# A change to a kernel

A Trainium2 kernel in raw Bass. Each change is traced through the code before it is run; then its result is given, and at the end why.

## The kernel

This version passes the check below.

~~~python
from contextlib import ExitStack
import concourse.bass as bass
from concourse import mybir
ALU = mybir.AluOpType
ACT = mybir.ActivationFunctionType
AX = mybir.AxisListType
F32 = mybir.dt.float32
F16 = mybir.dt.float16
U8 = mybir.dt.uint8
P = 128
EPS = 1e-5
MASKED = -1e30
EXP_ROOM = 64.0
Q_SCALE = 256.0
K_SCALE = 256.0
TINY = 1e-30
class Waits:
    def __init__(self, eng):
        self.eng, self.seen = eng, {}
    def __call__(self, sem, n):
        if n > self.seen.get(sem.name, 0):
            self.eng.wait_ge(sem, n)
            self.seen[sem.name] = n
def xattn_ffn_kernel(nc, x, ctx, mask, W_out, scale, log_C,
                     cn_w1, cn_b1, cn_w2, cn_b2, cn_w3, cn_b3, cn_w4, cn_b4,
                     gc_w1, gc_b1, gc_w2, gc_b2, gc_w3, gc_b3, adaptive_range, out):
    NB, S, E = x.shape
    KEYS = ctx.shape[1]
    H, DH = 16, 16
    TT = S // P
    EK = E // P
    PAIRS = H // 2
    HG = 4
    NG = H // HG
    SLOT = 2 * DH
    M2, M3 = cn_w2.shape[1], cn_w3.shape[1]
    G1, G2 = gc_w1.shape[1], gc_w2.shape[1]
    GROUP = 8
    CB = 4
    CT = CB * S
    HALF = CT // 2
    CYCLES = 3
    NORM_LAG = 3
    LAG = 4
    XR = 16
    NLOAD = 4
    BANK = 512
    NGROUPS = NB // GROUP
    with ExitStack() as stack:
        def sb(name, shape, dt=F32):
            return stack.enter_context(nc.sbuf_tensor(name, shape, dt))
        def sem(name):
            return stack.enter_context(nc.semaphore(name))
        ident = sb("ident", [P, P])
        ident16 = sb("ident16", [P, P], F16)
        ones = sb("ones", [P, P])
        wo_in = sb("wo_in", [P, EK, E])
        wo_t = sb("wo_t", [P, EK, E])
        w1 = sb("w1", [P, EK, E])
        w2 = sb("w2", [P, EK, M2])
        w3 = sb("w3", [P, M3])
        w4col = sb("w4col", [P, 1])
        w4rep = sb("w4rep", [P, 2, P])
        g1 = sb("g1", [P, EK, G1])
        g2 = sb("g2", [P, G2])
        g3col = sb("g3col", [P, 1])
        g3rep = sb("g3rep", [P, P])
        b1 = sb("b1", [P, EK])
        b2 = sb("b2", [P, 1])
        b3 = sb("b3", [P, 1])
        gb1 = sb("gb1", [P, 1])
        gb2 = sb("gb2", [P, 1])
        scal = sb("scal", [P, 8])
        half_b4 = sb("half_b4", [P, 1])
        half_gb3 = sb("half_gb3", [P, 1])
        sign = sb("sign", [P, 1])
        sign_ar = sb("sign_ar", [P, 1])
        cs_tok = sb("cs_tok", [P, 1])
        cs_glob = sb("cs_glob", [P, 1])
        cs_base = sb("cs_base", [P, 1])
        clip = sb("clip", [P, 1])
        shift = sb("shift", [P, 1])
        u_scale = sb("u_scale", [P, 1])
        mask_u8 = sb("mask_u8", [NB, KEYS], U8)
        mask_f = sb("mask_f", [NB, KEYS])
        exp_bias = sb("exp_bias", [KEYS, NB])
        xy = sb("xy", [P, XR, TT * E])
        cbuf = sb("cbuf", [KEYS, NLOAD, E])
        va = sb("va", [KEYS, 3, H, SLOT])
        stats1 = sb("stats1", [P, TT, 6])
        mv1 = sb("mv1", [P, 2, TT, 2])
        rstd1 = sb("rstd1", [P, 2, TT])
        var1 = sb("var1", [P, TT])
        var2 = sb("var2", [P, TT])
        neg_mean1 = sb("neg_mean1", [P, TT])
        neg_mean2 = sb("neg_mean2", [P, TT])
        minus_half = sb("minus_half", [P, TT])
        q_hat = sb("q_hat", [P, TT, E])
        q_hl = sb("q_hl", [P, 2, TT, PAIRS, 2, 2, 2 * DH], F16)
        k_max = sb("k_max", [KEYS, 1])
        k_amax = sb("k_amax", [KEYS, 1])
        k_inv = sb("k_inv", [KEYS, 1])
        t_scale = sb("t_scale", [KEYS, 4, 1])
        k_hat = sb("k_hat", [KEYS, E])
        kz = sb("kz", [KEYS, 2, H, 2, 2, 2 * DH], F16)
        q_st = sb("q_st", [P, 2, PAIRS, S], F16)
        k_st = sb("k_st", [P, 2, H, KEYS], F16)
        probs = sb("probs", [KEYS, 2, H, S])
        o_t = sb("o_t", [P, 2, NG, S])
        inv_sum = sb("inv_sum", [P, TT, H])
        o_tok = sb("o_tok", [P, TT, E])
        of_t = sb("of_t", [P, EK, S])
        stats2 = sb("stats2", [P, TT, 6])
        mv2 = sb("mv2", [P, TT, 2])
        rstd2 = sb("rstd2", [P, TT])
        f_hat = sb("f_hat", [P, TT, E])
        f_t = sb("f_t", [P, EK, GROUP * S])
        f_sum = sb("f_sum", [P, EK, GROUP])
        h1 = sb("h1", [P, 2, EK, CT])
        h2 = sb("h2", [P, 2, CT])
        h3 = sb("h3", [P, 2, HALF])
        coup = sb("coup", [P, 2, CT])
        move = sb("move", [P, EK, CT])
        gh1 = sb("gh1", [P, GROUP])
        gh2 = sb("gh2", [P, GROUP])
        gth = sb("gth", [P, GROUP])
        cs_batch = sb("cs_batch", [P, GROUP])
        ps = stack.enter_context(nc.psum_tensor("ps", [P, 8, BANK], F32))
        ps_flat = ps[:].rearrange("p b n -> p (b n)")
        SCORE_BANKS = ((0, 1), (2, 3))
        PV_BANKS = (4, 5)
        TR_BANK = 6
        X_BANK = 7
        L3_BANKS = (6, 5)
        L4_BANKS = (6, 4)
        def banks(first, n=1):
            return ps_flat[:, first * BANK:(first + n) * BANK]
        s_w = sem("s_w")
        s_mask = sem("s_mask")
        s_ldx = [sem(f"s_ldx{n}") for n in range(NLOAD)]
        s_ldc = [sem(f"s_ldc{n}") for n in range(NLOAD)]
        s_st = [sem(f"s_st{n}") for n in range(XR)]
        s_pool0, s_vec0, s_act0, s_pe0 = sem("s_pool0"), sem("s_vec0"), sem("s_act0"), sem("s_pe0")
        s_va = sem("s_va")
        s_stats = sem("s_stats")
        s_mv = sem("s_mv")
        s_var, s_var2 = sem("s_var"), sem("s_var2")
        s_mean, s_mean2 = sem("s_mean"), sem("s_mean2")
        s_rstd = sem("s_rstd")
        s_qhat = sem("s_qhat")
        s_qhi = sem("s_qhi")
        s_qlo = sem("s_qlo")
        s_qhl, s_kz = sem("s_qhl"), sem("s_kz")
        s_kmax, s_kamax, s_kinv = sem("s_kmax"), sem("s_kamax"), sem("s_kinv")
        s_tsc = sem("s_tsc")
        s_khat, s_khi, s_klo = sem("s_khat"), sem("s_khi"), sem("s_klo")
        s_qtr, s_ktr = sem("s_qtr"), sem("s_ktr")
        s_qst, s_kst = sem("s_qst"), sem("s_kst")
        s_score = sem("s_score")
        s_tanh = sem("s_tanh")
        s_exp = sem("s_exp")
        s_pv = sem("s_pv")
        s_ot = sem("s_ot")
        s_otr = sem("s_otr")
        s_inv = sem("s_inv")
        s_otok = sem("s_otok")
        s_oftr = sem("s_oftr")
        s_oft = sem("s_oft")
        s_proj = sem("s_proj")
        s_y = sem("s_y")
        s_stats2, s_mv2, s_rstd2, s_fhat = sem("s_stats2"), sem("s_mv2"), sem("s_rstd2"), sem("s_fhat")
        s_ftr = sem("s_ftr")
        s_ft = sem("s_ft")
        s_l1 = sem("s_l1")
        s_h1 = sem("s_h1")
        s_l2 = sem("s_l2")
        s_h2 = sem("s_h2")
        s_l3, s_h3 = sem("s_l3"), sem("s_h3")
        s_l4, s_th = sem("s_l4"), sem("s_th")
        s_coup = sem("s_coup")
        s_move = sem("s_move")
        s_upd = sem("s_upd")
        s_glob, s_gact, s_gcs = sem("s_glob"), sem("s_gact"), sem("s_gcs")
        s_back = sem("s_back")
        s_res = sem("s_res")
        n_weights = 0
        block = stack.enter_context(nc.Block())
        def col(ap):
            return ap.rearrange("(p a) -> p a", a=1)
        weight_loads = [
            (wo_in[:], W_out.rearrange("(k p) f -> p k f", p=P)),
            (w1[:], cn_w1.rearrange("(k p) f -> p k f", p=P)),
            (w2[:], cn_w2.rearrange("(k p) f -> p k f", p=P)),
            (w3[:], cn_w3),
            (w4col[0:M3, :], cn_w4), (w4col[M3:P, :], cn_w4),
            (g1[:], gc_w1.rearrange("(k p) f -> p k f", p=P)),
            (g2[:], gc_w2),
            (g3col[0:G2, :], gc_w3),
            (b1[:, 0:1], col(cn_b1[0:P])), (b1[:, 1:2], col(cn_b1[P:E])),
            (b2[:], col(cn_b2)),
            (b3[0:M3, :], col(cn_b3)), (b3[M3:P, :], col(cn_b3)),
            (gb1[:], col(gc_b1)),
            (gb2[0:G2, :], col(gc_b2)),
        ]
        for n, one in enumerate((scale, log_C, cn_b4, gc_b3, adaptive_range)):
            weight_loads.append((scal[:, n:n + 1], one.partition_broadcast(P)))
        n_weights = 16 * len(weight_loads)
        def slots():
            for i in range(-2, NB + LAG + 1):
                yield "attention", i
                done = i - LAG
                if done >= 0 and (done + 1) % GROUP == 0:
                    yield "ffn", done // GROUP
        def passes(g):
            n = g * CYCLES * 2
            for cyc in range(CYCLES):
                yield cyc, n + 2 * cyc, n + 2 * cyc + 1
        @block.sync
        def _(eng):
            wait = Waits(eng)
            eng.dma_start(mask_u8[:], mask.rearrange("b a k -> b (a k)")).then_inc(s_mask, 16)
            def load(b):
                if b >= XR:
                    wait(s_st[b % XR], 16 * (b // XR))
                if b >= NLOAD:
                    wait(s_stats, 2 * (b - NLOAD + 1))
                eng.dma_start(xy[:, b % XR, :], x[b].rearrange("(p t) e -> p (t e)", t=TT)) \
                   .then_inc(s_ldx[b % NLOAD], 16)
                if b >= NLOAD:
                    wait(s_khat, b - NLOAD + 1)
                    wait(s_va, b - NLOAD + 1)
                eng.dma_start(cbuf[:, b % NLOAD, :], ctx[b]).then_inc(s_ldc[b % NLOAD], 16)
            def store(b):
                wait(s_res, b + 1)
                eng.dma_start(out[b].rearrange("(p t) e -> p (t e)", t=TT), xy[:, b % XR, :]) \
                   .then_inc(s_st[b % XR], 16)
            late = []
            for kind, i in slots():
                if kind != "attention":
                    late = list(range(i * GROUP, (i + 1) * GROUP))
                    continue
                for b in late[:2]:
                    store(b)
                late = late[2:]
                if i == -2:
                    load(0)
                    load(1)
                    for dst, src in weight_loads:
                        eng.dma_start(dst, src).then_inc(s_w, 16)
                    load(2)
                elif 0 <= i + 4 < NB and i >= -1:
                    load(i + 4)
            for b in late:
                store(b)
            for n in range(XR):
                eng.wait_ge(s_st[n], 16 * (NB // XR))
        @block.gpsimd
        def _(eng):
            wait = Waits(eng)
            eng.memset(ident[:], 0.0).then_inc(s_pool0, 1)
            eng.memset(sign[:], 1.0).then_inc(s_pool0, 1)
            eng.wait_ge(s_pool0, 2)
            eng.affine_select(out=ident[:], in_=ident[:], compare_op=ALU.not_equal, fill=1.0, base=0,
                              pattern=[[-1, P]], channel_multiplier=1).then_inc(s_pool0, 1)
            eng.affine_select(out=sign[:], in_=sign[:], compare_op=ALU.is_ge, fill=-1.0, base=P // 2 - 1,
                              pattern=[[0, 1]], channel_multiplier=-1).then_inc(s_pool0, 1)
            eng.memset(ones[:], 1.0).then_inc(s_pool0, 1)
            eng.memset(va[:], 1.0).then_inc(s_pool0, 1)
            eng.memset(kz[:], 0.0).then_inc(s_pool0, 1)
            eng.memset(minus_half[:], -0.5).then_inc(s_pool0, 1)
            wait(s_pool0, 8)
            def prepare(b):
                wait(s_mv, 2 * (b + 1))
                if b >= 2:
                    wait(s_qhat, 2 * (b - 1))
                wait(s_rstd, b)
                eng.tensor_scalar(var1[:], mv1[:, b % 2, :, 1], EPS, None, ALU.add).then_inc(s_var, 1)
                wait(s_qhat, 2 * b)
                eng.tensor_scalar(neg_mean1[:], mv1[:, b % 2, :, 0], -1.0, None, ALU.mult).then_inc(s_mean, 1)
                wait(s_var, b + 1)
                eng.tensor_tensor(rstd1[:, b % 2, :], var1[:], minus_half[:], ALU.pow).then_inc(s_rstd, 1)
                wait(s_ldc[b % NLOAD], 16 * (b // NLOAD + 1))
                if b >= 3:
                    wait(s_pv, 2 * (b - 2))
                eng.tensor_scalar(va[:, b % 3, :, 0:DH], cbuf[:, b % NLOAD, :].rearrange("k (h d) -> k h d", d=DH),
                                  1.0, None, ALU.mult).then_inc(s_va, 1)
            def query_hat(b):
                wait(s_rstd, b + 1)
                wait(s_mean, b + 1)
                wait(s_qlo, b)
                for t in range(TT):
                    eng.tensor_scalar(q_hat[:, t, :], xy[:, b % XR, t * E:(t + 1) * E],
                                      neg_mean1[:, t:t + 1], rstd1[:, b % 2, t:t + 1],
                                      ALU.add, ALU.mult).then_inc(s_qhat, 1)
            def key_hat(b):
                wait(s_kinv, b + 1)
                wait(s_klo, b)
                eng.tensor_scalar(k_hat[:], cbuf[:, b % NLOAD, :], k_inv[:, 0:1], K_SCALE, ALU.mult, ALU.mult) \
                   .then_inc(s_khat, 1)
            def norm_2(b):
                wait(s_mv2, 2 * (b + 1))
                wait(s_fhat, 2 * b)
                eng.tensor_scalar(var2[:], mv2[:, :, 1], EPS, None, ALU.add).then_inc(s_var2, 1)
                eng.tensor_scalar(neg_mean2[:], mv2[:, :, 0], -1.0, None, ALU.mult).then_inc(s_mean2, 1)
                wait(s_var2, b + 1)
                eng.tensor_tensor(rstd2[:], var2[:], minus_half[:], ALU.pow).then_inc(s_rstd2, 1)
                wait(s_rstd2, b + 1)
                wait(s_mean2, b + 1)
                wait(s_ftr, b)
                for t in range(TT):
                    eng.tensor_scalar(f_hat[:, t, :], xy[:, b % XR, t * E:(t + 1) * E],
                                      neg_mean2[:, t:t + 1], rstd2[:, t:t + 1], ALU.add, ALU.mult).then_inc(s_fhat, 1)
            for kind, i in slots():
                if kind != "attention":
                    continue
                if 0 <= i - NORM_LAG < NB:
                    norm_2(i - NORM_LAG)
                if i + 2 < NB:
                    prepare(i + 2)
                    query_hat(i + 2)
                    key_hat(i + 2)
        @block.vector
        def _(eng):
            wait = Waits(eng)
            wait(s_pool0, 8)
            eng.tensor_copy(ident16[:], ident[:]).then_inc(s_vec0, 1)
            wait(s_mask, 16)
            eng.tensor_copy(mask_f[:], mask_u8[:]).then_inc(s_vec0, 1)
            def constants():
                wait(s_w, n_weights)
                eng.memset(w4rep[:], 0.0).then_inc(s_vec0, 1)
                eng.tensor_scalar(half_b4[:], scal[:, 2:3], 0.5, None, ALU.mult).then_inc(s_vec0, 1)
                eng.tensor_scalar(half_gb3[:], scal[:, 3:4], 0.5, None, ALU.mult).then_inc(s_vec0, 1)
                eng.tensor_scalar(sign_ar[:], scal[:, 4:5], sign[:, 0:1], None, ALU.mult).then_inc(s_vec0, 1)
                eng.tensor_scalar(cs_base[:], sign[:], 0.1, None, ALU.mult).then_inc(s_vec0, 1)
                eng.tensor_scalar(u_scale[:], scal[:, 0:1], 1.0 / (Q_SCALE * K_SCALE * DH ** 0.5), None, ALU.mult) \
                   .then_inc(s_vec0, 1)
                eng.tensor_scalar(g3rep[0:G2, :], ones[0:G2, :], g3col[0:G2, 0:1], None, ALU.mult).then_inc(s_vec0, 1)
                wait(s_vec0, 9)
                eng.tensor_scalar(w4rep[0:M3, 0, :], ones[0:M3, :], w4col[0:M3, 0:1], None, ALU.mult).then_inc(s_vec0, 1)
                eng.tensor_scalar(w4rep[M3:P, 1, :], ones[M3:P, :], w4col[M3:P, 0:1], None, ALU.mult).then_inc(s_vec0, 1)
                eng.tensor_scalar(cs_tok[:], sign_ar[:], 0.3, None, ALU.mult).then_inc(s_vec0, 1)
                eng.tensor_scalar(cs_glob[:], sign_ar[:], 0.7, None, ALU.mult).then_inc(s_vec0, 1)
                wait(s_act0, 1)
                eng.tensor_scalar(shift[:], clip[:], -EXP_ROOM, 0.0, ALU.add, ALU.max).then_inc(s_vec0, 1)
                wait(s_pe0, 2)
                eng.tensor_copy(wo_t[:].rearrange("p k e -> p (k e)"), banks(X_BANK)).then_inc(s_vec0, 1)
                wait(s_vec0, 15)
                eng.tensor_scalar(exp_bias[:], banks(TR_BANK)[0:KEYS, 0:NB], MASKED, shift[0:KEYS, 0:1],
                                  ALU.mult, ALU.subtract).then_inc(s_vec0, 1)
            def stats(b):
                wait(s_ldx[b % NLOAD], 16 * (b // NLOAD + 1))
                for t in range(TT):
                    wait(s_mv, 2 * b)
                    eng.bn_stats(stats1[:, t, :], xy[:, b % XR, t * E:(t + 1) * E]).then_inc(s_stats, 1)
                if b >= 2:
                    wait(s_rstd, b - 1)
                    wait(s_mean, b - 1)
                for t in range(TT):
                    wait(s_stats, 2 * b + t + 1)
                    eng.bn_aggr(mv1[:, b % 2, t, :], stats1[:, t, :]).then_inc(s_mv, 1)
            def key_max(b):
                wait(s_ldc[b % NLOAD], 16 * (b // NLOAD + 1))
                wait(s_kamax, b)
                eng.tensor_reduce(k_max[:], cbuf[:, b % NLOAD, :], AX.X, ALU.max, apply_absolute_value=True) \
                   .then_inc(s_kmax, 1)
            def key_scale(b):
                wait(s_kmax, b + 1)
                wait(s_tsc, b)
                eng.tensor_scalar(k_amax[:], k_max[:], TINY, None, ALU.max).then_inc(s_kamax, 1)
            def key_inverse(b):
                wait(s_kamax, b + 1)
                wait(s_khat, b)
                eng.reciprocal(k_inv[:], k_amax[:]).then_inc(s_kinv, 1)
                if b >= 4:
                    wait(s_tanh, NG * (b - 3))
                eng.tensor_scalar(t_scale[:, b % 4, :], k_amax[:], u_scale[0:KEYS, 0:1], 1.0, ALU.mult, ALU.mult) \
                   .then_inc(s_tsc, 1)
            HEAD = 4 * 2 * DH
            def kz_heads(b, part):
                z = kz[:, b % 2, 0, part, 0, :]
                return bass.AP(z.tensor, z.offset, [list(z.ap[0]), [2 * HEAD, PAIRS], [HEAD + DH, 2], [1, DH]])
            def key_high(b):
                wait(s_khat, b + 1)
                if b >= 2:
                    wait(s_ktr, 2 * (b - 1))
                eng.tensor_copy(kz_heads(b, 0), k_hat[:].rearrange("k (p j d) -> k p j d", j=2, d=DH)) \
                   .then_inc(s_khi, 1)
            def key_low(b):
                wait(s_khi, b + 1)
                eng.tensor_tensor(kz_heads(b, 1), k_hat[:].rearrange("k (p j d) -> k p j d", j=2, d=DH),
                                  kz_heads(b, 0), ALU.subtract).then_inc(s_klo, 1)
            def key_twice(b):
                wait(s_klo, b + 1)
                eng.tensor_copy(kz[:, b % 2, :, :, 1, :], kz[:, b % 2, :, :, 0, :]).then_inc(s_kz, 1)
            q_pairs = q_hat[:].rearrange("p t (a d) -> p (t a) d", d=2 * DH)
            def q_part(b, part):
                return q_hl[:, b % 2].rearrange("p t a r h d -> p (t a) r h d")[:, :, 0, part, :]
            def query_high(b):
                wait(s_qhat, 2 * (b + 1))
                if b >= 2:
                    wait(s_qtr, 2 * (b - 1))
                eng.tensor_scalar(q_part(b, 0), q_pairs, Q_SCALE, None, ALU.mult).then_inc(s_qhi, 1)
            def query_low(b):
                wait(s_qhi, b + 1)
                eng.scalar_tensor_tensor(q_part(b, 1), q_pairs, Q_SCALE, q_part(b, 0),
                                         ALU.mult, ALU.subtract).then_inc(s_qlo, 1)
            def query_twice(b):
                wait(s_qlo, b + 1)
                both = q_hl[:, b % 2].rearrange("p t a r h d -> p (t a) r (h d)")
                eng.tensor_copy(both[:, :, 1, :], both[:, :, 0, :]).then_inc(s_qhl, 1)
            def q_stack(b, t):
                wait(s_qtr, 2 * b + t + 1)
                if b >= 2:
                    wait(s_score, NG * (b - 1))
                eng.tensor_copy(q_st[:, b % 2, :, t * P:(t + 1) * P],
                                banks(TR_BANK).bitcast(F16).rearrange("p (a q) -> p a q", q=P)).then_inc(s_qst, 1)
            def k_stack(b, n):
                wait(s_ktr, 2 * b + n + 1)
                if b >= 2:
                    wait(s_score, NG * (b - 1))
                eng.tensor_copy(k_st[:, b % 2, n * PAIRS:(n + 1) * PAIRS, :],
                                banks(TR_BANK).bitcast(F16)[:, 0:PAIRS * KEYS].rearrange("p (a q) -> p a q", q=KEYS)) \
                   .then_inc(s_kst, 1)
            def divide(b):
                for t in range(TT):
                    heads = banks(PV_BANKS[t]).rearrange("p (h s) -> p h s", s=SLOT)
                    wait(s_otr, 2 * b + t + 1)
                    wait(s_otok, 2 * (b - 1) + t + 1)
                    eng.reciprocal(inv_sum[:, t, :], heads[:, :, DH]).then_inc(s_inv, 1)
                for t in range(TT):
                    heads = banks(PV_BANKS[t]).rearrange("p (h s) -> p h s", s=SLOT)
                    wait(s_inv, 2 * b + t + 1)
                    wait(s_oftr, b)
                    eng.tensor_tensor(o_tok[:, t, :].rearrange("p (h d) -> p h d", d=DH), heads[:, :, 0:DH],
                                      inv_sum[:, t, :].unsqueeze(2).to_broadcast([P, H, DH]), ALU.mult) \
                       .then_inc(s_otok, 1)
            def attn_features(b):
                wait(s_oftr, b + 1)
                wait(s_proj, b)
                eng.tensor_copy(of_t[:].rearrange("p k q -> p (k q)"), banks(X_BANK)).then_inc(s_oft, 1)
            def residual(b):
                wait(s_proj, b + 1)
                eng.tensor_tensor(xy[:, b % XR, :], xy[:, b % XR, :], banks(X_BANK), ALU.add).then_inc(s_y, 1)
            def stats_2(b):
                wait(s_y, b + 1)
                wait(s_mv2, 2 * b)
                for t in range(TT):
                    eng.bn_stats(stats2[:, t, :], xy[:, b % XR, t * E:(t + 1) * E]).then_inc(s_stats2, 1)
                wait(s_rstd2, b)
                wait(s_mean2, b)
                for t in range(TT):
                    wait(s_stats2, 2 * b + t + 1)
                    eng.bn_aggr(mv2[:, t, :], stats2[:, t, :]).then_inc(s_mv2, 1)
            def update(g, chunk, n):
                wait(s_gcs, g + 1)
                for half in range(2):
                    turn = 2 * n + half
                    wait(s_th, turn + 1)
                    for b in range(half * CB // 2, (half + 1) * CB // 2):
                        c = coup[:, chunk, b * S:(b + 1) * S]
                        eng.tensor_scalar(c, c, cs_tok[:, 0:1], cs_batch[:, chunk * CB + b:chunk * CB + b + 1],
                                          ALU.mult, ALU.add).then_inc(s_coup, 1)
                    wait(s_coup, (turn + 1) * CB // 2)
                    if turn >= 2:
                        wait(s_upd, EK * (turn - 1))
                    tok = slice(chunk * CT + half * HALF, chunk * CT + (half + 1) * HALF)
                    here = slice(half * HALF, (half + 1) * HALF)
                    for k in range(EK):
                        eng.tensor_tensor(move[:, k, here], f_t[:, 1 - k, tok], coup[:, chunk, here], ALU.mult) \
                           .then_inc(s_move, 1)
                    for k in range(EK):
                        wait(s_move, EK * (turn + 1))
                        eng.tensor_tensor(f_t[:, k, tok], f_t[:, k, tok], move[:, k, here],
                                          (ALU.add, ALU.subtract)[k]).then_inc(s_upd, 1)
            def results(b):
                wait(s_back, b + 1)
                eng.tensor_tensor(xy[:, b % XR, :], xy[:, b % XR, :], banks(PV_BANKS[b % 2]), ALU.add) \
                   .then_inc(s_res, 1)
            late = []
            for kind, i in slots():
                if kind == "attention":
                    new, nxt, old, last = i + 2, i + 1, i - 2, i - NORM_LAG
                    fresh, ahead, past, normed = new < NB, 0 <= nxt < NB, 0 <= old < NB, 0 <= last < NB
                    if normed:
                        residual(last)
                        stats_2(last)
                    for b in late[:2]:
                        results(b)
                    late = late[2:]
                    if ahead:
                        q_stack(nxt, 0)
                    if past:
                        divide(old)
                    if fresh:
                        stats(new)
                    if i == -2:
                        constants()
                    if ahead:
                        q_stack(nxt, 1)
                    if fresh:
                        key_max(new)
                        key_scale(new)
                        key_inverse(new)
                    if ahead:
                        k_stack(nxt, 0)
                    if past:
                        attn_features(old)
                    if fresh:
                        query_high(new)
                        key_high(new)
                    if ahead:
                        k_stack(nxt, 1)
                    if fresh:
                        query_low(new)
                        key_low(new)
                        query_twice(new)
                        key_twice(new)
                else:
                    for cyc, na, nb in passes(i):
                        if cyc == 0:
                            wait(s_gact, 3 * (i + 1))
                            eng.tensor_scalar(cs_batch[:], gth[:], cs_glob[:, 0:1], cs_base[:, 0:1],
                                              ALU.mult, ALU.add).then_inc(s_gcs, 1)
                            wait(s_gcs, i + 1)
                        update(i, 0, na)
                        update(i, 1, nb)
                    late = list(range(i * GROUP, (i + 1) * GROUP))
            for b in late:
                results(b)
        @block.scalar
        def _(eng):
            wait = Waits(eng)
            wait(s_w, n_weights)
            eng.activation(clip[:], scal[:, 1:2], ACT.Exp).then_inc(s_act0, 1)
            def tanh(b, n):
                wait(s_score, NG * b + n + 1)
                wait(s_tsc, b + 1)
                if b >= 2:
                    wait(s_pv, 2 * (b - 2) + n // 2 + 1)
                first = SCORE_BANKS[n % 2][0]
                eng.activation(probs[:, b % 2, n * HG:(n + 1) * HG, :].rearrange("k h q -> k (h q)"),
                               banks(first, 2)[0:KEYS, :], ACT.Tanh, scale=t_scale[:, b % 4, :]).then_inc(s_tanh, 1)
            def exp(b, n):
                wait(s_tanh, NG * b + 2 * n + 2)
                p = probs[:, b % 2, 2 * n * HG:2 * (n + 1) * HG, :].rearrange("k h q -> k (h q)")
                eng.activation(p, p, ACT.Exp, scale=clip[0:KEYS, 0:1], bias=exp_bias[:, b:b + 1]).then_inc(s_exp, 1)
            def attn_out(b, n):
                wait(s_pv, 2 * b + n + 1)
                if b >= 2:
                    wait(s_otr, 2 * (b - 1))
                eng.activation(o_t[:, b % 2, 2 * n:2 * n + 2, :].rearrange("p c q -> p (c q)"),
                               banks(PV_BANKS[n]), ACT.Copy).then_inc(s_ot, 1)
            def features(b):
                wait(s_ftr, b + 1)
                if b >= GROUP:
                    g = b // GROUP
                    wait(s_back, b - GROUP + 1)
                    wait(s_glob, 3 * g)
                at = b % GROUP
                for k in range(EK):
                    eng.activation(f_t[:, k, at * S:(at + 1) * S], banks(X_BANK)[:, k * S:(k + 1) * S],
                                   ACT.Identity, accum_out=f_sum[:, k, at:at + 1]).then_inc(s_ft, 1)
            def gelu1(n, chunk):
                if n >= 2:
                    wait(s_l2, 2 * (n - 1))
                for m in range(EK):
                    wait(s_l1, 2 * n + m + 1)
                    eng.activation(h1[:, chunk, m, :], banks(SCORE_BANKS[m][0], 2), ACT.Gelu, bias=b1[:, m:m + 1]) \
                       .then_inc(s_h1, 1)
            def gelu2(n, chunk, half):
                wait(s_l2, 2 * n + half + 1)
                if n >= 2:
                    wait(s_l3, n - 1)
                eng.activation(h2[:, chunk, half * HALF:(half + 1) * HALF], banks(PV_BANKS[half]), ACT.Gelu,
                               bias=b2[:, 0:1]).then_inc(s_h2, 1)
            def gelu3(n, chunk):
                wait(s_l3, n + 1)
                if n >= 2:
                    wait(s_l4, 2 * (n - 1))
                eng.activation(h3[:, chunk, :], banks(L3_BANKS[chunk]), ACT.Gelu, bias=b3[:, 0:1]).then_inc(s_h3, 1)
            def token_tanh(n, chunk, half):
                wait(s_l4, 2 * n + half + 1)
                if n >= 2:
                    wait(s_move, EK * (2 * (n - 2) + half + 1))
                eng.activation(coup[:, chunk, half * HALF:(half + 1) * HALF], banks(L4_BANKS[half]), ACT.Tanh,
                               scale=0.5, bias=half_b4[:, 0:1]).then_inc(s_th, 1)
            wait(s_vec0, 16)
            for kind, i in slots():
                if kind == "attention":
                    on, past = 0 <= i < NB, 0 <= i - 1 < NB
                    if on:
                        tanh(i, 0)
                        tanh(i, 1)
                        exp(i, 0)
                    if 0 <= i - LAG < NB:
                        features(i - LAG)
                    if past:
                        attn_out(i - 1, 1)
                    if on:
                        tanh(i, 2)
                        tanh(i, 3)
                        exp(i, 1)
                        attn_out(i, 0)
                else:
                    glob = banks(TR_BANK)
                    for cyc, na, nb in passes(i):
                        gelu1(na, 0)
                        if cyc == 0:
                            wait(s_glob, 3 * i + 1)
                            eng.activation(gh1[:], glob[:, 0:GROUP], ACT.Gelu, bias=gb1[:, 0:1], scale=1.0 / S) \
                               .then_inc(s_gact, 1)
                        gelu1(nb, 1)
                        if cyc == 0:
                            wait(s_glob, 3 * i + 2)
                            eng.activation(gh2[0:G2, :], glob[0:G2, GROUP:2 * GROUP], ACT.Gelu, bias=gb2[0:G2, 0:1]) \
                               .then_inc(s_gact, 1)
                        gelu2(na, 0, 0)
                        gelu2(na, 0, 1)
                        if cyc == 0:
                            wait(s_glob, 3 * i + 3)
                            if i:
                                wait(s_gcs, i)
                            eng.activation(gth[:], glob[:, 2 * GROUP:3 * GROUP], ACT.Tanh, scale=0.5,
                                           bias=half_gb3[:, 0:1]).then_inc(s_gact, 1)
                        gelu2(nb, 1, 0)
                        gelu3(na, 0)
                        gelu2(nb, 1, 1)
                        token_tanh(na, 0, 0)
                        token_tanh(na, 0, 1)
                        gelu3(nb, 1)
                        token_tanh(nb, 1, 0)
                        token_tanh(nb, 1, 1)
        @block.tensor
        def _(eng):
            wait = Waits(eng)
            reader = {}
            def claim(*which):
                for bank in which:
                    if bank in reader:
                        wait(*reader[bank])
            def read_by(s, n, *which):
                for bank in which:
                    reader[bank] = (s, n)
            wait(s_pool0, 4)
            wait(s_w, n_weights)
            for k in range(EK):
                for m in range(EK):
                    last = eng.transpose(banks(X_BANK)[:, k * E + m * P:k * E + (m + 1) * P],
                                         wo_in[:, m, k * P:(k + 1) * P], ident[:])
            last.then_inc(s_pe0, 1)
            wait(s_vec0, 2)
            eng.transpose(banks(TR_BANK)[0:KEYS, 0:NB], mask_f[:], ident[0:NB, 0:NB]).then_inc(s_pe0, 1)
            read_by(s_vec0, 16, X_BANK, TR_BANK)
            def query_stack(b, t):
                wait(s_qhl, b + 1)
                claim(TR_BANK)
                dst = banks(TR_BANK).bitcast(F16)
                for pair in range(PAIRS):
                    last = eng.transpose(dst[:, pair * P:(pair + 1) * P],
                                         q_hl[:, b % 2, t, pair].rearrange("p r h d -> p (r h d)"), ident16[:])
                last.then_inc(s_qtr, 1)
                read_by(s_qst, 2 * b + t + 1, TR_BANK)
            def key_stack(b, n):
                wait(s_kz, b + 1)
                claim(TR_BANK)
                dst = banks(TR_BANK).bitcast(F16)
                for j in range(PAIRS):
                    last = eng.transpose(dst[:, j * KEYS:(j + 1) * KEYS],
                                         kz[:, b % 2, n * PAIRS + j].rearrange("k h r d -> k (h r d)"),
                                         ident16[0:KEYS, 0:KEYS])
                last.then_inc(s_ktr, 1)
                read_by(s_kst, 2 * b + n + 1, TR_BANK)
            def scores(b, n):
                wait(s_qst, 2 * (b + 1))
                wait(s_kst, 2 * b + n // 2 + 1)
                pair_of_banks = SCORE_BANKS[n % 2]
                claim(*pair_of_banks)
                for j in range(HG):
                    h = n * HG + j
                    last = eng.matmul(banks(pair_of_banks[0], 2)[0:KEYS, j * S:(j + 1) * S],
                                      k_st[:, b % 2, h, :], q_st[:, b % 2, h // 2, :], start=True, stop=True)
                last.then_inc(s_score, 1)
                read_by(s_tanh, NG * b + n + 1, *pair_of_banks)
            def weighted_values(b, n):
                wait(s_exp, 2 * b + n + 1)
                wait(s_va, b + 1)
                claim(PV_BANKS[n])
                for c in (2 * n, 2 * n + 1):
                    for j in range(HG):
                        h = c * HG + j
                        last = eng.matmul(banks(PV_BANKS[n])[j * SLOT:(j + 1) * SLOT, (c % 2) * S:(c % 2 + 1) * S],
                                          va[:, b % 3, h, :], probs[:, b % 2, h, :], start=True, stop=True,
                                          tile_position=(0, j * SLOT))
                last.then_inc(s_pv, 1)
                read_by(s_ot, 2 * b + n + 1, PV_BANKS[n])
            def attn_to_tokens(b):
                wait(s_ot, 2 * (b + 1))
                for t in range(TT):
                    claim(PV_BANKS[t])
                    for c in range(NG):
                        last = eng.transpose(banks(PV_BANKS[t])[:, c * P:(c + 1) * P],
                                             o_t[:, b % 2, c, t * P:(t + 1) * P], ident[:])
                    last.then_inc(s_otr, 1)
                    read_by(s_otok, 2 * b + t + 1, PV_BANKS[t])
            def attn_to_features(b):
                wait(s_otok, 2 * (b + 1))
                claim(X_BANK)
                for k in range(EK):
                    for t in range(TT):
                        last = eng.transpose(banks(X_BANK)[:, k * S + t * P:k * S + (t + 1) * P],
                                             o_tok[:, t, k * P:(k + 1) * P], ident[:])
                last.then_inc(s_oftr, 1)
                read_by(s_oft, b + 1, X_BANK)
            def project(b):
                wait(s_oft, b + 1)
                claim(X_BANK)
                for t in range(TT):
                    for k in range(EK):
                        last = eng.matmul(banks(X_BANK)[:, t * E:(t + 1) * E], of_t[:, k, t * P:(t + 1) * P],
                                          wo_t[:, k, :], start=(k == 0), stop=(k == EK - 1))
                last.then_inc(s_proj, 1)
                read_by(s_y, b + 1, X_BANK)
            def norm_to_features(b):
                wait(s_fhat, 2 * (b + 1))
                claim(X_BANK)
                for k in range(EK):
                    for t in range(TT):
                        last = eng.transpose(banks(X_BANK)[:, k * S + t * P:k * S + (t + 1) * P],
                                             f_hat[:, t, k * P:(k + 1) * P], ident[:])
                last.then_inc(s_ftr, 1)
                read_by(s_ft, 2 * (b + 1), X_BANK)
            def layer1(g, n, chunk):
                if n < 2 * CYCLES * g + 2:
                    wait(s_ft, 2 * (g * GROUP + (chunk + 1) * CB))
                for m in range(EK):
                    claim(*SCORE_BANKS[m])
                for half in range(2):
                    if n >= 2 * CYCLES * g + 2:
                        wait(s_upd, EK * (2 * (n - 2) + half + 1))
                    tok = chunk * CT + half * HALF
                    for m in range(EK):
                        for k in range(EK):
                            last = eng.matmul(banks(SCORE_BANKS[m][half]), w1[:, k, m * P:(m + 1) * P],
                                              f_t[:, k, tok:tok + HALF], start=(k == 0), stop=(k == EK - 1))
                        if half:
                            last.then_inc(s_l1, 1)
                for m in range(EK):
                    read_by(s_h1, 2 * n + m + 1, *SCORE_BANKS[m])
            def layer2(n, chunk, half):
                wait(s_h1, 2 * (n + 1))
                claim(PV_BANKS[half])
                for k in range(EK):
                    last = eng.matmul(banks(PV_BANKS[half]), w2[:, k, :], h1[:, chunk, k, half * HALF:(half + 1) * HALF],
                                      start=(k == 0), stop=(k == EK - 1))
                last.then_inc(s_l2, 1)
                read_by(s_h2, 2 * n + half + 1, PV_BANKS[half])
            def layer3(n, chunk):
                wait(s_h2, 2 * (n + 1))
                claim(L3_BANKS[chunk])
                for half in range(2):
                    last = eng.matmul(banks(L3_BANKS[chunk])[half * M3:(half + 1) * M3, :], w3[:],
                                      h2[:, chunk, half * HALF:(half + 1) * HALF], start=True, stop=True,
                                      tile_position=(0, half * M3))
                last.then_inc(s_l3, 1)
                read_by(s_h3, n + 1, L3_BANKS[chunk])
            def layer4(n, chunk):
                wait(s_h3, n + 1)
                for half in range(2):
                    claim(L4_BANKS[half])
                    eng.matmul(banks(L4_BANKS[half]), w4rep[:, half, :], h3[:, chunk, :], start=True, stop=True) \
                       .then_inc(s_l4, 1)
                    read_by(s_th, 2 * n + half + 1, L4_BANKS[half])
            def global_net(g, layer):
                dst = banks(TR_BANK)
                if layer == 0:
                    wait(s_ft, 2 * (g + 1) * GROUP)
                    claim(TR_BANK)
                    for k in range(EK):
                        last = eng.matmul(dst[:, 0:GROUP], g1[:, k, :], f_sum[:, k, :], start=(k == 0), stop=(k == EK - 1))
                else:
                    wait(s_gact, 3 * g + layer)
                    if layer == 1:
                        last = eng.matmul(dst[0:G2, GROUP:2 * GROUP], g2[:], gh1[:], start=True, stop=True)
                    else:
                        last = eng.matmul(dst[:, 2 * GROUP:3 * GROUP], g3rep[0:G2, :], gh2[0:G2, :],
                                          start=True, stop=True)
                last.then_inc(s_glob, 1)
                read_by(s_gact, 3 * g + layer + 1, TR_BANK)
            def to_tokens(b, n):
                wait(s_upd, EK * (2 * n + (b % CB) // (CB // 2) + 1))
                bank, at = PV_BANKS[b % 2], b % GROUP
                claim(bank)
                for t in range(TT):
                    for k in range(EK):
                        last = eng.transpose(banks(bank)[:, t * E + k * P:t * E + (k + 1) * P],
                                             f_t[:, k, at * S + t * P:at * S + (t + 1) * P], ident[:])
                last.then_inc(s_back, 1)
                read_by(s_res, b + 1, bank)
            late = []
            for kind, i in slots():
                if kind == "attention":
                    nxt, done, old = i + 1, i - 1, i - 2
                    on, ahead, past, older = 0 <= i < NB, 0 <= nxt < NB, 0 <= done < NB, 0 <= old < NB
                    if on:
                        scores(i, 0)
                        scores(i, 1)
                    for b, n in late[:2]:
                        to_tokens(b, n)
                    late = late[2:]
                    if ahead:
                        query_stack(nxt, 0)
                    if 0 <= i - LAG < NB:
                        norm_to_features(i - LAG)
                    if older:
                        attn_to_tokens(old)
                    if ahead:
                        query_stack(nxt, 1)
                    if past:
                        weighted_values(done, 1)
                    if on:
                        scores(i, 2)
                        scores(i, 3)
                    if ahead:
                        key_stack(nxt, 0)
                    if older:
                        attn_to_features(old)
                    if on:
                        weighted_values(i, 0)
                    if ahead:
                        key_stack(nxt, 1)
                    if older:
                        project(old)
                else:
                    for cyc, na, nb in passes(i):
                        layer1(i, na, 0)
                        if cyc == 0:
                            global_net(i, 0)
                        layer1(i, nb, 1)
                        if cyc == 0:
                            global_net(i, 1)
                        layer2(na, 0, 0)
                        layer2(na, 0, 1)
                        if cyc == 0:
                            global_net(i, 2)
                        layer2(nb, 1, 0)
                        layer3(na, 0)
                        layer2(nb, 1, 1)
                        layer4(na, 0)
                        layer3(nb, 1)
                        layer4(nb, 1)
                    first = i * GROUP
                    late = [(first + k, na if k < CB else nb) for k in range(GROUP)]
            for b, n in late:
                to_tokens(b, n)
_INS = ['x', 'ctx_1024', 'mask_Bx1xS2_bk0', 'L0_xattn_W_out', 'L0_xattn_scale', 'L0_xattn_log_C',
        'L0_ffn_cn_w1', 'L0_ffn_cn_b1', 'L0_ffn_cn_w2', 'L0_ffn_cn_b2', 'L0_ffn_cn_w3', 'L0_ffn_cn_b3',
        'L0_ffn_cn_w4', 'L0_ffn_cn_b4', 'L0_ffn_gc_w1', 'L0_ffn_gc_b1', 'L0_ffn_gc_w2', 'L0_ffn_gc_b2',
        'L0_ffn_gc_w3', 'L0_ffn_gc_b3', 'L0_ffn_adaptive_range']
def kernel(**inputs):
    import numpy as _np
    import concourse.bacc as _bacc
    from concourse import mybir as _mybir
    from concourse.bass_utils import run_bass_kernel_spmd as _run
    nc = _bacc.Bacc("TRN2", target_bir_lowering=False, num_devices=1)
    arrays, args = {}, []
    for name in _INS:
        a = _np.ascontiguousarray(inputs[name])
        a = a.reshape(a.shape or (1,))
        arrays[f"in_{name}_dram"] = a
        args.append(nc.dram_tensor(f"in_{name}_dram", a.shape, _mybir.dt.from_np(a.dtype), kind="ExternalInput").ap())
    shape = tuple(inputs['x'].shape)
    args.append(nc.dram_tensor("out_0_dram", shape, _mybir.dt.float32, kind="ExternalOutput").ap())
    xattn_ffn_kernel(nc, *args)
    r = _run(nc, [arrays], core_ids=[0])
    return r.results[0]["out_0_dram"]
~~~

## The check

Each version is built for the chip and then run in the instruction-level simulator with its race detector on. The run must end, and the outputs must be finite and agree with the reference within bounds. A version can fail by a data race, a semaphore race, a deadlock, NaN or inf, wrong values, a read of memory that it has not written, or a refusal by the build. The simulator fills memory that was never written with NaN and refuses most reads of bytes that still belong to an earlier tile. The race detector takes semaphore waits and drains, with what follows from them, as order. Queue order serves between TensorE's matmuls and transposes, except in the row-tile case below; on another engine it does not order a compute instruction's write after an earlier compute instruction's read, whatever the distance. It also counts as data races, when nothing orders them, two engines on one PSUM bank and 32-partition quadrant, reads included; two matmuls from different row tiles of one tiling mode into one bank and quadrant; and two Pool instructions in which different Q7 cores both read or both write the same 16 partitions, the cores being counted from each operand's start partition. A wait on an engine's compute instruction covers its earlier compute instructions. Most reads of SBUF or PSUM bytes last written under another tensor's name are refused, padding included.

## Change 1, to the kernel above

~~~diff
--- before.py
+++ after.py
@@ -310,12 +310,18 @@
                 for t in range(TT):
                     eng.tensor_scalar(f_hat[:, t, :], xy[:, b % XR, t * E:(t + 1) * E],
                                       neg_mean2[:, t:t + 1], rstd2[:, t:t + 1], ALU.add, ALU.mult).then_inc(s_fhat, 1)
+            early = None
             for kind, i in slots():
-                if kind != "attention":
+                if kind == "ffn":
+                    i = early = i * GROUP + GROUP + LAG
+                    if i + 2 < NB:
+                        prepare(i + 2)
+                        query_hat(i + 2)
+                        key_hat(i + 2)
                     continue
                 if 0 <= i - NORM_LAG < NB:
                     norm_2(i - NORM_LAG)
-                if i + 2 < NB:
+                if i + 2 < NB and i != early:
                     prepare(i + 2)
                     query_hat(i + 2)
                     key_hat(i + 2)
@@ -452,39 +458,34 @@
                 for t in range(TT):
                     wait(s_stats2, 2 * b + t + 1)
                     eng.bn_aggr(mv2[:, t, :], stats2[:, t, :]).then_inc(s_mv2, 1)
-            def update(g, chunk, n):
-                wait(s_gcs, g + 1)
-                for half in range(2):
-                    turn = 2 * n + half
-                    wait(s_th, turn + 1)
-                    for b in range(half * CB // 2, (half + 1) * CB // 2):
-                        c = coup[:, chunk, b * S:(b + 1) * S]
-                        eng.tensor_scalar(c, c, cs_tok[:, 0:1], cs_batch[:, chunk * CB + b:chunk * CB + b + 1],
-                                          ALU.mult, ALU.add).then_inc(s_coup, 1)
-                    wait(s_coup, (turn + 1) * CB // 2)
-                    if turn >= 2:
-                        wait(s_upd, EK * (turn - 1))
-                    tok = slice(chunk * CT + half * HALF, chunk * CT + (half + 1) * HALF)
-                    here = slice(half * HALF, (half + 1) * HALF)
-                    for k in range(EK):
-                        eng.tensor_tensor(move[:, k, here], f_t[:, 1 - k, tok], coup[:, chunk, here], ALU.mult) \
-                           .then_inc(s_move, 1)
-                    for k in range(EK):
-                        wait(s_move, EK * (turn + 1))
-                        eng.tensor_tensor(f_t[:, k, tok], f_t[:, k, tok], move[:, k, here],
-                                          (ALU.add, ALU.subtract)[k]).then_inc(s_upd, 1)
+            def update(n, chunk, half):
+                turn = 2 * n + half
+                wait(s_coup, (turn + 1) * CB // 2)
+                if turn >= 2:
+                    wait(s_upd, EK * (turn - 1))
+                tok = slice(chunk * CT + half * HALF, chunk * CT + (half + 1) * HALF)
+                here = slice(half * HALF, (half + 1) * HALF)
+                for k in range(EK):
+                    eng.tensor_tensor(move[:, k, here], f_t[:, 1 - k, tok], coup[:, chunk, here], ALU.mult) \
+                       .then_inc(s_move, 1)
+                for k in range(EK):
+                    wait(s_move, EK * (turn + 1))
+                    eng.tensor_tensor(f_t[:, k, tok], f_t[:, k, tok], move[:, k, here],
+                                      (ALU.add, ALU.subtract)[k]).then_inc(s_upd, 1)
             def results(b):
                 wait(s_back, b + 1)
                 eng.tensor_tensor(xy[:, b % XR, :], xy[:, b % XR, :], banks(PV_BANKS[b % 2]), ALU.add) \
                    .then_inc(s_res, 1)
-            late = []
+            def second_norm(b):
+                residual(b)
+                stats_2(b)
+            late, rest, early = [], None, None
             for kind, i in slots():
                 if kind == "attention":
                     new, nxt, old, last = i + 2, i + 1, i - 2, i - NORM_LAG
-                    fresh, ahead, past, normed = new < NB, 0 <= nxt < NB, 0 <= old < NB, 0 <= last < NB
-                    if normed:
-                        residual(last)
-                        stats_2(last)
+                    fresh, ahead, past = new < NB and i != early, 0 <= nxt < NB, 0 <= old < NB
+                    if 0 <= last < NB and i != early:
+                        second_norm(last)
                     for b in late[:2]:
                         results(b)
                     late = late[2:]
@@ -498,6 +499,9 @@
                         constants()
                     if ahead:
                         q_stack(nxt, 1)
+                    if rest is not None:
+                        update(rest, 1, 1)
+                        rest = None
                     if fresh:
                         key_max(new)
                         key_scale(new)
@@ -517,14 +521,34 @@
                         query_twice(new)
                         key_twice(new)
                 else:
+                    early = i * GROUP + GROUP + LAG
+                    new = early + 2
+                    if early - NORM_LAG < NB:
+                        second_norm(early - NORM_LAG)
+                    if new < NB:
+                        stats(new)
+                        key_max(new)
+                        key_scale(new)
+                        key_inverse(new)
+                        query_high(new)
+                        key_high(new)
+                        query_low(new)
+                        key_low(new)
+                        query_twice(new)
+                        key_twice(new)
                     for cyc, na, nb in passes(i):
                         if cyc == 0:
                             wait(s_gact, 3 * (i + 1))
+                            if i:
+                                wait(s_coup, i * CYCLES * GROUP)
                             eng.tensor_scalar(cs_batch[:], gth[:], cs_glob[:, 0:1], cs_base[:, 0:1],
                                               ALU.mult, ALU.add).then_inc(s_gcs, 1)
-                            wait(s_gcs, i + 1)
-                        update(i, 0, na)
-                        update(i, 1, nb)
+                        update(na, 0, 0)
+                        update(na, 0, 1)
+                        update(nb, 1, 0)
+                        if cyc < CYCLES - 1:
+                            update(nb, 1, 1)
+                    rest = nb
                     late = list(range(i * GROUP, (i + 1) * GROUP))
             for b in late:
                 results(b)
@@ -579,12 +603,18 @@
                 if n >= 2:
                     wait(s_l4, 2 * (n - 1))
                 eng.activation(h3[:, chunk, :], banks(L3_BANKS[chunk]), ACT.Gelu, bias=b3[:, 0:1]).then_inc(s_h3, 1)
-            def token_tanh(n, chunk, half):
+            def coupling(g, n, chunk, half):
                 wait(s_l4, 2 * n + half + 1)
                 if n >= 2:
                     wait(s_move, EK * (2 * (n - 2) + half + 1))
                 eng.activation(coup[:, chunk, half * HALF:(half + 1) * HALF], banks(L4_BANKS[half]), ACT.Tanh,
                                scale=0.5, bias=half_b4[:, 0:1]).then_inc(s_th, 1)
+                wait(s_gcs, g + 1)
+                wait(s_th, 2 * n + half + 1)
+                for b in range(half * CB // 2, (half + 1) * CB // 2):
+                    c = coup[:, chunk, b * S:(b + 1) * S]
+                    eng.activation(c, c, ACT.Identity, scale=cs_tok[:, 0:1],
+                                   bias=cs_batch[:, chunk * CB + b:chunk * CB + b + 1]).then_inc(s_coup, 1)
             wait(s_vec0, 16)
             for kind, i in slots():
                 if kind == "attention":
@@ -626,11 +656,11 @@
                         gelu2(nb, 1, 0)
                         gelu3(na, 0)
                         gelu2(nb, 1, 1)
-                        token_tanh(na, 0, 0)
-                        token_tanh(na, 0, 1)
+                        coupling(i, na, 0, 0)
+                        coupling(i, na, 0, 1)
                         gelu3(nb, 1)
-                        token_tanh(nb, 1, 0)
-                        token_tanh(nb, 1, 1)
+                        coupling(i, nb, 1, 0)
+                        coupling(i, nb, 1, 1)
         @block.tensor
         def _(eng):
             wait = Waits(eng)
~~~

### Trace

1. Hunks in order.
- Pool: in an `"ffn"` slot, `early = i * GROUP + GROUP + LAG`, and `prepare`, `query_hat`, `key_hat` of `early + 2` now run there; the attention slot `early` skips them. Touches `var1`, `neg_mean1`, `rstd1`, `va`, `q_hat`, `k_hat`.
- Vector: `update` takes one half. Its `coup` scaling and its `s_gcs`, `s_th` waits leave.
- Vector: `residual` and `stats_2` are wrapped as `second_norm`. In slot `early` that call and the `fresh` work are skipped.
- Vector: `update(rest, 1, 1)` runs in the next attention slot, after `q_stack(nxt, 1)`.
- Vector FFN slot: `second_norm(early - 3)`, then `stats` through `key_twice` for `early + 2`, then `cs_batch` with a wait on `s_coup`, then three or four updates per cycle.
- Scalar: `token_tanh` becomes `coupling`, which also scales `coup` in place and increments `s_coup`.

2. Slot numbers. `slots()` yields attention i, then ffn when `i - LAG + 1` is a multiple of 8. For g=0 that follows attention 11, so `early` = 12 and `new` = 14. For g=1 it follows attention 19, giving 20 and 22. `early` therefore is the attention slot directly after the FFN, and batch 14 moves from after FFN 0 to within it. The other attention slots are unchanged.

3. Is batch 14 loaded by then? Sync issues `load(14)` in slot 10. It needs `s_stats` 22, `s_khat` 11 and `s_va` 11, all from batch 10, prepared in slot 8. For b=22 it also needs `s_st[6]` at 16; `store(6)` is issued in slot 15 and `load(22)` in slot 18. Loads do not depend on the coming FFN.

4. `second_norm(9)` in FFN 0: `residual` waits `s_proj` 10. TensorE runs `project(old)` with old=9 in slot 11, before its FFN. `stats_2(9)` waits `s_rstd2` 9 and `s_mean2` 9, from `norm_2(8)` in Pool's slot 11. Both are available, and `xy` slot 9 and `X_BANK` are guarded by `s_proj`.

5. `stats(14)` on Vector waits `s_ldx[2]` 64, `s_mv` 28, `s_rstd` 13 and `s_mean` 13. Pool's slot 11 prepared batch 13, leaving `s_rstd` at 14. `s_mv` then reaches 30. `key_max`, `key_scale`: `s_kamax` 14 and `s_tsc` 14 come from batch 13. `key_inverse(14)` waits `s_khat` 14 (Pool slot 11) and `s_tanh` 4*11=44 (tanh of batch 10, Scalar slot 10). All precede the FFN, so Vector reaches `query_high(14)`.

6. `query_high(14)` waits `s_qhat` 2*(14+1)=30. Only Pool's `query_hat(14)` supplies increments 29 and 30, and it is issued after the whole of `prepare(14)`. Can Pool finish `prepare(14)`? Its waits in order: `s_mv` 30, met; `s_qhat` 26, met; `s_rstd` 14, met; then `s_qhat` 28, `s_var` 15, met. `s_ldc[2]` 64 is met. The last is `if b >= 3: wait(s_pv, 2 * (b - 2))`, that is `s_pv` >= 24, guarding `va[:, 14 % 3]`, the slot read by batch 11.

7. Counting `s_pv` on TensorE up to FFN 0. Slot i runs `weighted_values(done, 1)` with done=i-1 and later `weighted_values(i, 0)`.
- Slot 0: (0,0), count 1.
- Slot 1: (0,1), (1,0), count 3.
- Slot 5: count 11.
- Slot 11: (10,1), (11,0), count 2*11+1 = 23.

The 24th increment is `weighted_values(11, 1)`, which TensorE issues only in slot 12, after every instruction of FFN 0. So Pool stops at its `va` write with `s_pv` at 23.

8. Can TensorE pass FFN 0 without Vector? Cycle 0 has na=0, nb=1. In cycle 1, `layer1(0, 2, 0)` has n=2 >= `2 * CYCLES * g + 2` = 2, so it executes `wait(s_upd, EK * (2 * (n - 2) + half + 1))` = `s_upd` 2. Those increments come from `update(0, 0, 0)` on Vector, placed after the whole `new` block in the FFN branch. Vector is stopped at `query_high(14)`. TensorE therefore cannot leave cycle 1, and may stop before.

9. An earlier stop exists through Scalar: `coupling(0, 0, 0, 0)` performs tanh, then `wait(s_gcs, g + 1)` = 1. The `cs_batch` instruction giving `s_gcs` also follows `query_high(14)` on Vector. Scalar stops there, so `s_th` stays at 1; `layer4(0)` can fill both its banks, while `layer4(1)` lacks `s_h3` 2. TensorE stops there, still before slot 12.

10. The circle closed: Pool waits for TensorE's slot 12 (`s_pv` 24); TensorE waits for Scalar and Vector; Scalar waits for `s_gcs` from Vector; Vector waits for `s_qhat` 30 from Pool. Every queue is held by an explicit `wait_ge`, so timing does not matter. In the old order Pool reached this wait too, but Vector's batch-14 work came after its updates, so the FFN could drain.

11. Does it depend on NB? The block runs only if `new < NB`, 14 < NB. NB is not printed as a number. The last Sync loop waits `16 * (NB // XR)` on each of 16 store semaphores, which fits NB a multiple of 16; the smallest, 16, already includes batch 14.

12. Remaining places. `coup` scaling waits on `s_th` of the same half, closing the in-place read after write, and `update` waits `s_coup` 2*(turn+1): turn 0 gives 2 of the two increments per half. `cs_batch` rewriting waits `s_coup` 24*i, equal to 12 turns of 2. For g=1 its `gth` input waits `s_gact` 6. The Identity operands are SBUF [P,1] columns, which ScalarE accepts as scale and bias. No `s_gcs` wait is missing on the new reader.

13. `rest` = 5 runs in slot 12 as `update(5, 1, 1)`, turn 11, with `s_coup` 24 needed and `s_upd` 20. `to_tokens` of batches 6 and 7 comes in slot 15 and waits `s_upd` 24; slots 12 and 13 need chunk 0 only, and slot 14 needs turn 10. The final FFN follows slot NB+3, and slot NB+4 still exists to drain `rest`. This part is sound, but the run does not reach it.

14. Weighing: no race or illegal operand was found in the work before the first FFN, and the stop at `s_pv` 23 against 24 is certain on every schedule for NB of 16 or more. The forecast is a deadlock in FFN 0, with Pool, Vector, Scalar and TensorE all waiting.

Verdict before the run: it deadlocks (chance of passing: 3 in 100).

### Result

The version deadlocked.

~~~text
DeadlockException: Deadlock detected!
simulate(): machine quiescent with 18 timeline(s) still parked — deadlock:
  core 0 I-11072: parked on SemWait { wait: SyncWait { sync_type: semaphore, id: 177, ant_name: Some("s_h3"), wait_mode: sem_ge_imm, wait_value: Some(2), wait_reg: None }, receive_overhead_ns: 12 }
  core 0 I-143: parked on SemWait { wait: SyncWait { sync_type: semaphore, id: 187, ant_name: Some("s_res"), wait_mode: sem_ge_imm, wait_value: Some(1), wait_reg: None }, receive_overhead_ns: 0 }
  core 0 I-3193: parked on SemWait { wait: SyncWait { sync_type: semaphore, id: 138, ant_name: Some("s_qhat"), wait_mode: sem_ge_imm, wait_value: Some(30), wait_reg: None }, receive_overhead_ns: 7 }
[cut]
~~~

## Trying a fix

Steps 6 to 10 found it: `s_qhat` 30 is Vector's wait in `query_high(14)`, `s_h3` 2 TensorE's in `layer4(1)`, `s_res` 1 Sync's in `store(0)`; the rest is cut. Only the `va` write needs `s_pv` 24, so it alone must follow FFN 0.

~~~diff
--- before.py
+++ after.py
@@ -281,4 +281,5 @@
                 eng.tensor_tensor(rstd1[:, b % 2, :], var1[:], minus_half[:], ALU.pow).then_inc(s_rstd, 1)
                 wait(s_ldc[b % NLOAD], 16 * (b // NLOAD + 1))
+            def values(b):
                 if b >= 3:
                     wait(s_pv, 2 * (b - 2))
@@ -326,4 +327,6 @@
                     query_hat(i + 2)
                     key_hat(i + 2)
+                if i + 2 < NB:
+                    values(i + 2)
         @block.vector
         def _(eng):
~~~

Pool now reaches `query_hat(14)` and `key_hat(14)` without `s_pv` 24. `values(14)` runs in slot 12, whose `weighted_values(11, 1)` supplies that count; its readers and `load(18)` still wait on `s_va`. Each batch still gives `s_va` once and in order, and no memory is added. The remaining risk is a race in the moved updates or `coup` scaling, which the deadlock hid; their waits count out. Chance of passing: 88 in 100.

The patched version passed the check.

The pass confirms that the deadlock is gone with `prepare(14)`, `query_hat(14)` and `key_hat(14)` still in the FFN slot; the patched version was not run on a chip. The patch cures the fault: `va` keeps its `s_pv` guard. It gives up having batch 14's `va` copy issued ahead of slot 12, and places that copy after `key_hat` in the other slots too. No other place needs mending.

## Why change 1 failed

The deciding rule comes from the code: each queue issues in order, and here the explicit waits form a cycle. The same `s_pv` wait stands in the passing kernel. There Vector did the FFN updates before batch 14, so TensorE could reach slot 12. The Trainium skill's page "Debugging Trainium Hangs" lists an unsatisfiable set of semaphore waits as a cause of hangs, so a chip would hang too (not run).

The trace in hindsight. Steps 6 and 7 decided it, and they hold. Step 9 placed TensorE's stop, which the message confirms. Step 11 inferred the size of NB, which is not printed; the parked wait of batch 14 settles that its block runs. The trace named no second fault. Steps 12 and 13, on `coup` and `rest`, are borne out in the simulator by the patched version, which keeps those lines.

To carry over. When a block of work is moved ahead of a phase on one engine, list every wait in the helpers it calls and count whether each increment is issued before that phase on its producer's queue. An increment that comes later closes a deadlock only if its producer cannot reach it until something queued behind the moved work, or waiting on it, is done. A wait guarding an unrelated buffer, such as `va` inside `prepare`, can hold back the value that the moved work needs.
